# A change to a kernel

A Trainium2 kernel in raw Bass. Each change is traced through the code before it is run; then its result is given, and at the end why.

## The inputs

From the reference program:

~~~python
kernel_name = 'mk_gnn_ffn_d4_gnn_r32_64c004'
~~~

The reference program's inputs, by name, type and shape:

~~~text
x: float32 [3125, 256]
src: int32 [50000]
dst: int32 [50000]
edge_attr_4: float32 [50000, 4]
edge_attr_8: float32 [50000, 8]
L0_gnn_W: float32 [256, 256]
L0_gnn_a: float32 [512]
L0_ffn_router_w: float32 [32, 256]
L0_ffn_router_b: float32 [32]
L0_ffn_W1: float32 [32, 256, 64]
L0_ffn_b1: float32 [32, 64]
L0_ffn_W2: float32 [32, 64, 256]
L0_ffn_b2: float32 [32, 256]
L1_gnn_w1_s: float32 [64, 64]
L1_gnn_w1_v: float32 [64, 64]
L1_gnn_wsc_s: float32 [64, 64]
L1_gnn_wsc_v: float32 [64, 64]
L1_gnn_w2_s: float32 [128, 64]
L1_gnn_w2_v: float32 [128, 64]
L1_gnn_fc_w1: float32 [8, 64]
L1_gnn_fc_w2: float32 [64, 64]
L1_gnn_fc_w3: float32 [64, 256]
L1_gnn_g_s: float32 [64]
L1_gnn_g_v: float32 [64]
L1_ffn_router_w1: float32 [256, 128]
L1_ffn_router_b1: float32 [128]
L1_ffn_router_w2: float32 [128, 6]
L1_ffn_router_b2: float32 [6]
L1_ffn_expert_w1: float32 [6, 256, 256]
L1_ffn_expert_b1: float32 [6, 256]
L1_ffn_expert_w2: float32 [6, 256, 256]
L1_ffn_expert_b2: float32 [6, 256]
L1_ffn_expert_w3: float32 [6, 256, 256]
L1_ffn_expert_b3: float32 [6, 256]
L2_gnn_Wq: float32 [256, 256]
L2_gnn_bq: float32 [256]
L2_gnn_Wk: float32 [256, 256]
L2_gnn_bk: float32 [256]
L2_gnn_Wv: float32 [256, 256]
L2_gnn_bv: float32 [256]
L2_gnn_Wo: float32 [256, 256]
L2_gnn_bo: float32 [256]
L2_gnn_W1: float32 [256, 512]
L2_gnn_b1: float32 [512]
L2_gnn_W2: float32 [512, 256]
L2_gnn_b2: float32 [256]
L2_gnn_g1: float32 [256]
L2_gnn_be1: float32 [256]
L2_gnn_g2: float32 [256]
L2_gnn_be2: float32 [256]
L2_ffn_Wr: float32 [256, 8]
L2_ffn_br: float32 [8]
L2_ffn_W1: float32 [8, 256, 256]
L2_ffn_b1: float32 [8, 256]
L2_ffn_g1: float32 [8, 256]
L2_ffn_be1: float32 [8, 256]
L2_ffn_m1: float32 [8, 256]
L2_ffn_v1: float32 [8, 256]
L2_ffn_W2: float32 [8, 256, 256]
L2_ffn_b2: float32 [8, 256]
L2_ffn_g2: float32 [8, 256]
L2_ffn_be2: float32 [8, 256]
L2_ffn_m2: float32 [8, 256]
L2_ffn_v2: float32 [8, 256]
L2_ffn_Wo: float32 [8, 256, 256]
L2_ffn_bo: float32 [8, 256]
L3_gnn_W: float32 [4, 256, 64]
L3_gnn_att: float32 [4, 128]
L3_ffn_router_w: float32 [8, 256]
L3_ffn_w1: float32 [8, 256, 256]
L3_ffn_b1: float32 [8, 256]
L3_ffn_w2: float32 [8, 256, 256]
L3_ffn_b2: float32 [8, 256]
~~~

## The kernel

This version passes the check below. Parts that the changes do not touch are left out, as marked.

~~~python
from collections import namedtuple
from contextlib import ExitStack
import concourse.bass as bass
from concourse import mybir
FP = mybir.dt.float32
BF = mybir.dt.bfloat16
F16 = mybir.dt.float16
I32 = mybir.dt.int32
U32 = mybir.dt.uint32
ALU = mybir.AluOpType
ACT = mybir.ActivationFunctionType
AX = mybir.AxisListType
# ... lines 13 to 15 left out
NT = 25
# ... lines 17 to 33 left out
        self.sem, self.base, self.n, self.step = sem, base, n, step
    def at(self, i):
        return self.sem, self.base + (i + 1) * self.step
# ... lines 37 to 41 left out
        self.marks = marks
    def sem(self, i):
        return self.marks[i % len(self.marks)].sem
    def at(self, i):
        return self.marks[i % len(self.marks)].at(i // len(self.marks))
# ... lines 47 to 51 left out
        self.sem, self.n = sem, 0
    def up(self):
        self.n += 1
        return self.sem
    def now(self):
        return self.sem, self.n
def due(i, lag, n):
    return [i - lag] if 0 <= i - lag < n else []
def build(nc, A, out, stop=8):
    ctx = ExitStack()
    with ctx:
# ... lines 63 to 67 left out
        def marks(name, n, step=1):
            if name not in counted:
                counted[name] = [ctx.enter_context(nc.semaphore(name)), 0]
            m = Marks(counted[name][0], counted[name][1], n, step)
            counted[name][1] += n * step
            return m
        def ring(name, buffers, n, transfers=1, first=0):
            return Ring([marks(f"{name}{first + b}", len(range(b, n, buffers)), 16 * transfers) for b in range(buffers)])
        P, V, S, Q = [Own(ctx.enter_context(nc.semaphore(f"own_{n}"))) for n in ("pe", "dve", "act", "pool")]
        X = sb("X", [128, NT, D])
# ... lines 78 to 89 left out
        mv = sb("mv", [128, NT, 2])
        eps = sb("eps", [128, 3])
        TAF = sb("TAF", [128, NH])
        rstd = sb("rstd", [128, NT])
# ... lines 94 to 127 left out
        PB = [ctx.enter_context(nc.psum_tensor(f"PB{i}", [128, 512], FP)) for i in range(8)]
# ... lines 129 to 150 left out
        made = marks("made", 1)
# ... lines 152 to 154 left out
        def setup():
            ici = XNT[:, 1, NP_ - NC:NP_].bitcast(I32)
            def pool(e):
# ... lines 158 to 168 left out
                e.iota(ici, pattern=[[1, NC]], base=0, channel_multiplier=0).then_inc(made.sem, 1)
                e.wait_ge(*consts.last)
            def dve(e):
                e.memset(ones[:, :], 1.0)
                e.memset(onesb[:, :], 1.0)
                e.memset(eps[:, 0:1], 1e-5)
                e.memset(eps[:, 1:2], 1e-3)
                e.memset(eps[:, 2:3], NOBODY)
                e.memset(X[:, NT - 1, :], 0.0)
                e.wait_ge(*made.last)
# ... lines 179 to 193 left out
        def rank(T, n, E, table, ntt, bits, pos=None, scratch=None):
# ... lines 195 to 202 left out
            W = region([128, n])
# ... lines 204 to 297 left out
        late = {}
        def tile_stats(e, t):
            if t == 0:
                late["layer"] = late.get("layer", -1) + 1
            head = late.get(("head", late["layer"]))
            e.bn_stats(out=stats[:, t, :], in_=X[:, t, :]).then_inc(V.up(), 1)
            bn[t] = V.now()
            if t:
                e.wait_ge(*bn[t - 1])
                m = e.bn_aggr(out=mv[:, t - 1, :], in_=stats[:, t - 1, :])
                if head and t % 5 == 0:
                    m.then_inc(head.norm.moments.sem, 1)
                else:
                    m.then_inc(V.up(), 1)
            if head and t >= head.LAG:
                head.dve_normal(e, t - head.LAG)
        class Norm:
# ... lines 315 to 320 stand in the diff
                self.dve_rstd(e)
            def dve_rstd(self, e):
                e.wait_ge(*self.deviations.last)
                e.reciprocal(rstd[:, :], rstd[:, :]).then_inc(V.up(), 1)
                e.wait_ge(*V.now())
            def act(self, e, scale=1.0):
# ... lines 327 to 338 stand in the diff
                    m = e.activation(waste[:, t, :], src[:, t, :], ACT.Copy, scale=1.0 / D, accum_out=mv[:, t, 0:1])
                m.then_inc(S.up(), 1)
                e.wait_ge(*S.now())
                for t in range(NT):
                    m = e.activation(waste[:, t, :], src[:, t, :], ACT.Square, bias=mv[:, t, 0:1], scale=-1.0,
                                     accum_out=mv[:, t, 1:2])
                m.then_inc(self.moments.sem, 1)
                self.act(e, 1.0 / D)
        def normal(e, dst, src, t):
            return e.tensor_scalar(dst, src[:, t, :], mv[:, t, 0:1], rstd[:, t:t + 1], ALU.subtract, ALU.mult)
        class Turns:
            def __init__(self, xn, nb, bank=0, names=("rows", "turned", "xnt")):
                self.xn, self.nb, self.bank = xn, nb, bank
                self.norm = None
# ... lines 353 to 370 left out
            def act(self, e, t):
                if self.norm:
                    self.norm.act_part(e, t)
                e.wait_ge(*self.turned.at(t))
                e.activation(XNT[:, :, t * 128:(t + 1) * 128],
                             PB[self.bank + t % 2][:, 0:256].rearrange("p (k n) -> p k n", k=2), ACT.Copy).then_inc(self.xnt.sem, 1)
            def act_affine(self, e, t, gc, bc):
                e.wait_ge(*self.turned.at(t))
                e.activation(XNT[:, 0, t * 128:(t + 1) * 128], PB[self.bank + t % 2][:, 0:128], ACT.Identity,
                             bias=bc[:, 0:1], scale=gc[:, 0:1])
                e.activation(XNT[:, 1, t * 128:(t + 1) * 128], PB[self.bank + t % 2][:, 128:256], ACT.Identity,
                             bias=bc[:, 1:2], scale=gc[:, 1:2]).then_inc(self.xnt.sem, 1)
        class Head:
            LAG = 7
            def __init__(self, layer, norm, turns):
                self.norm, self.turns = norm, turns
                turns.norm = norm
                late["head", layer] = self
            def dve_normal(self, e, t):
                if t % 5 == 0:
                    of = slice(t, t + 5)
                    e.wait_ge(*self.norm.deviations.at(t // 5))
                    e.reciprocal(rstd[:, of], rstd[:, of]).then_inc(V.up(), 1)
                    e.wait_ge(*V.now())
                normal(e, self.turns.xn[:, t, :], X, t).then_inc(self.turns.rows.sem, 1)
            def dve_last(self, e):
                e.wait_ge(*bn[NT - 1])
                e.bn_aggr(out=mv[:, NT - 1, :], in_=stats[:, NT - 1, :]).then_inc(self.norm.moments.sem, 1)
# ... lines 399 to 402 left out
        class Sort:
# ... lines 404 to 568 left out
            def act_move(self, e, c):
# ... lines 570 to 576 left out
                for k in range(2):
                    m = e.activation(self.L[:, c % self.RB, k, :], self.lanes[:, b % 2, j, :], ACT.Copy,
                                     scale=self.N2[:, c, k:k + 1])
# ... lines 580 to 602 left out
        class Fine:
            BLOCKS, ROWS, ROUNDS = 4, NC // 4, 16
            def __init__(self, turn_bank, back_bank):
# ... lines 606 to 613 left out
                self.taken = marks("selected", 1)
# ... lines 615 to 628 left out
            def dve_take(self, e):
                n, KT = self.ROWS, self.KT
                e.wait_ge(*self.turned.last)
                e.tensor_copy(KT[0:n].rearrange("p b l -> p (b l)"), PB[self.bank][0:n, :]).then_inc(self.taken.sem, 1)
                self.at = [self.taken.last] * self.BLOCKS
# ... lines 634 to 664 left out
        def l0_gnn():
            K, O = [region([128, EC], I32) for _ in range(2)]
# ... lines 667 to 686 left out
            mixed = marks("mixed", 1)
            wx = marks("wx", 1)
            norm = Norm()
# ... lines 690 to 763 left out
            def pe_project(e):
# ... lines 765 to 769 left out
                m.then_inc(mixed.sem, 1)
# ... lines 771 to 784 left out
            def act_project(e):
                norm.act_all(e, X, xflat.rearrange("p (t d) -> p t d", d=D))
                for i in range(NT + 2):
# ... lines 788 to 791 left out
                    for t in due(i, 2, NT):
# ... lines 793 to 796 left out
                        e.activation(hb[:, t % 4, 0:257], PB[2 + t % 2][:, 0:257], ACT.Copy).then_inc(h_kept.sem, 1)
            def dve_project(e):
                e.wait_ge(*mixed.last)
# ... lines 800 to 811 left out
            GB, OB, TB, EB = 6, 9, 3, 4
# ... lines 813 to 837 left out
            x_done = marks("x_done", NT)
# ... lines 839 to 923 left out
            def act_edges(e):
                e.wait_ge(*cleared.last)
                for i in range(SG + 10):
                    for g in due(i, 8, SG):
# ... lines 928 to 931 left out
                        for j in range(G):
                            m = e.activation(msg[:, g % 2, j, 0:258], Gt[:, g % GB, j, :], ACT.Copy,
                                             scale=ev[:, g % EB, j:j + 1])
                            if j % 2:
                                m.then_inc(weighed.sem, 1)
                    for g in due(i, 7, SG):
                        e.wait_ge(*leaked.at(g))
                        e.activation(ev[:, g % EB, :], lr[:, g % EB, :], ACT.Exp, scale=-1.0).then_inc(weight.sem, 1)
                    for g in due(i, 3, SG):
# ... lines 941 to 943 left out
                        e.activation(OHT[:, g % TB, :], PB[g % 2][:, :], ACT.Copy).then_inc(oht_kept.sem, 1)
                    act_dst(e, i)
                e.wait_ge(*rowsums.last)
                for t in range(NT):
                    e.activation(ACC[:, t, 0:256], ACC[:, t, 0:256], ACT.Relu, scale=rs[:, t:t + 1]).then_inc(scaled.sem, 1)
            def dve_edges(e):
# ... lines 950 to 981 left out
                e.reciprocal(rs, rs).then_inc(rowsums.sem, 1)
                for t in range(NT):
                    e.wait_ge(*scaled.at(t))
                    e.tensor_tensor(X[:, t, :], X[:, t, :], ACC[:, t, 0:256], ALU.add).then_inc(x_done.sem, 1)
                    e.wait_ge(*x_done.at(t))
# ... lines 987 to 1013 left out
        class LinearRouter:
# ... lines 1015 to 1024 left out
            def sp(self, e):
                e.dma_start(self.w, halves_of(self.weight)).then_inc(self.weights.sem, 16)
                if self.b is not None:
                    e.dma_start(self.b, self.bias.partition_broadcast(128)).then_inc(self.weights.sem, 16)
# ... lines 1029 to 1060 left out
        class HiddenRouter:
# ... lines 1062 to 1097 left out
            def act(self, e, turns):
                for i in range(NT + 4):
# ... lines 1100 to 1103 left out
                    for g in (g for g in range(7) if i == min(NT, 4 * g + 4) + 1):
                        n0, n1 = g * 512, min(NP_, (g + 1) * 512)
                        e.wait_ge(*self.hidden.at(g))
                        e.activation(self.rh[:, n0:n1], PB[2 + g % 2][:, 0:n1 - n0], ACT.Relu,
                                     bias=self.b1).then_inc(self.hidden_kept.sem, 1)
# ... lines 1109 to 1114 left out
        class Softmax:
# ... lines 1116 to 1121 left out
            def dve(self, e, lgt):
# ... lines 1123 to 1129 left out
                e.reciprocal(mx, mx).then_inc(V.up(), 1)
# ... lines 1131 to 1155 left out
        class TwoBySoftmax:
# ... lines 1157 to 1161 left out
            def dve(self, e, lgt, top, ix, rw):
# ... lines 1163 to 1169 left out
                e.reciprocal(rw[:, 0, :], d).then_inc(V.up(), 1)
# ... lines 1171 to 1177 left out
        class TwoByShare:
# ... lines 1179 to 1181 left out
            def dve(self, e, lgt, top, ix, rw):
# ... lines 1183 to 1189 left out
                e.reciprocal(d, d).then_inc(V.up(), 1)
# ... lines 1191 to 1196 left out
        def routed(begun, E, K, NS, dims, W, B, columns, func, router, choose, keep=False, fine=None, last=False,
                   head=None):
# ... lines 1199 to 1227 left out
            norm = Norm(5 if head else 1)
            turns = Turns(xs, NT)
            if head:
                head = Head(layer, norm, turns)
# ... lines 1232 to 1239 left out
            assert not head or not low or cur[0] <= at
# ... lines 1241 to 1250 left out
            made = marks("relued", NS)
            stored = ring("gathered" if direct else "rec_in", YB, NS, first=NB)
            returned = ring("rec_in", 5, 5, 2) if direct else ring("gathered", 4, NT)
            x_done = marks("x_done", NT, K)
            def x_at(n):
                return x_done.sem, x_done.base + n + 1
# ... lines 1257 to 1268 left out
            def sp(e):
                if head:
# ... lines 1271 to 1273 left out
                if not head:
# ... lines 1275 to 1293 left out
                else:
                    e.wait_ge(*rows_out.last)
                    for i in range(NS + 2 * top_l + 4):
                        for s in due(i, 2 * top_l + 4, NS):
                            e.wait_ge(*made.at(s))
# ... lines 1299 to 1303 left out
            def pe(e):
                if not head:
# ... lines 1306 to 1312 left out
                if fine:
                    e.wait_ge(*fine.taken.last)
# ... lines 1315 to 1317 left out
                for i in range(NS + 2 * top_l + 3):
                    for s in due(i, 2 * top_l + 2, NS):
                        tile = tile_of(e, f"pe{top_l}", TTR, s, E)
                        e.wait_ge(*hidden[top_l - 1].at(s))
                        if s >= 2:
                            e.wait_ge(*made.at(s - 2))
# ... lines 1324 to 1349 left out
                if fine:
                    e.wait_ge(*made.last)
                    fine.pe_back(e)
            def act(e):
                if not head:
                    e.wait_ge(*begun.last)
                    norm.act(e)
# ... lines 1357 to 1362 left out
                for i in range(NS + 2 * top_l + 2):
                    for l in range(top_l - 1, -1, -1):
                        w = min(128, dims[l + 1])
                        for s in due(i, 2 * l + 3, NS):
# ... lines 1367 to 1370 left out
                            for c in range(halves(l + 1)):
                                m = e.activation(aT[l + 1][0:w, s % 2, c * 128:(c + 1) * 128],
                                                 PB[2 + 2 * l + s % 2][0:w, c * 128:(c + 1) * 128], func,
                                                 bias=Bc[l][:, bass.ds(tile * halves(l + 1) + c, 1)])
                            m.then_inc(hidden[l].sem, 1)
                    for s in due(i, 1, NS):
# ... lines 1377 to 1379 left out
                        e.activation(aT[0][:, s % 2, :], PB[s % 2][:, 0:256], ACT.Copy).then_inc(flips_kept.sem, 1)
                if direct:
                    results_back(e, 1)
            def dve(e):
                e.wait_ge(*begun.last)
                e.memset(lgt, NOBODY).then_inc(V.up(), 1)
                if head:
                    head.dve_last(e)
                else:
                    norm.dve_last(e)
# ... lines 1390 to 1412 left out
                for i in range(NS + 2 * top_l + 1):
                    for s in due(i, 2 * top_l + 1, NS):
# ... lines 1415 to 1423 left out
                        m.then_inc(made.sem, 1)
# ... lines 1425 to 1441 left out
                for t in range(NT):
                    if direct and t % 5 == 0:
                        e.wait_ge(*returned.at(t // 5))
                    for k in range(K):
# ... lines 1446 to 1450 left out
                        if K == 1:
                            e.tensor_tensor(X[:, t, :], X[:, t, :], xs[:, n % 4, :], ALU.add).then_inc(x_done.sem, 1)
                        else:
                            e.scalar_tensor_tensor(out=X[:, t, :], in0=back[k][:, t, :], scalar=rw[:, k, t:t + 1],
                                                   in1=X[:, t, :], op0=ALU.mult, op1=ALU.add).then_inc(x_done.sem, 1)
                    if not last:
                        e.wait_ge(*x_done.at(t))
                        tile_stats(e, t)
            def pool(e):
                if direct:
# ... lines 1461 to 1464 left out
                    for i in range(NS + 2 * top_l + 4):
                        for s in due(i, 2 * top_l + 4, NS):
                            e.wait_ge(*made.at(s))
# ... lines 1468 to 1498 left out
            return Stage(pe, dve, act, pool, sp), x_done
        class Inverse:
            STEP = 5
            def __init__(self, n, NS, pos, spare):
# ... lines 1503 to 1515 left out
                self.late = region([128, NS])
# ... lines 1517 to 1528 left out
            def act(self, e):
                e.wait_ge(*self.split.last)
                e.wait_ge(*self.columned.last)
                e.activation(self.where[:, :, 1, :], self.where[:, :, 1, :], ACT.Copy, scale=self.own).then_inc(self.owned.sem, 1)
            def dve(self, e):
# ... lines 1534 to 1559 left out
                e.tensor_scalar(self.late, high, NT + 0.5, -float(NP_), ALU.is_gt, ALU.mult).then_inc(V.up(), 1)
                e.wait_ge(*V.now())
                e.scalar_tensor_tensor(out=self.none, in0=self.row, scalar=-128.0, in1=self.none, op0=ALU.add, op1=ALU.add)
                e.scalar_tensor_tensor(out=self.late, in0=self.row, scalar=-128.0, in1=self.late, op0=ALU.add,
                                       op1=ALU.add).then_inc(V.up(), 1)
                e.wait_ge(*V.now())
                e.tensor_scalar(self.late, self.late, 0.0, None, ALU.max)
                e.tensor_copy(self.to, self.none).then_inc(V.up(), 1)
                e.wait_ge(*V.now())
                e.tensor_copy(self.source, self.late).then_inc(self.found.sem, 1)
# ... lines 1570 to 1581 left out
        def l1_ffn(begun):
            return routed(begun, 6, 2, 55, [256] * 4, [A["L1_ffn_expert_w1"], A["L1_ffn_expert_w2"], A["L1_ffn_expert_w3"]],
                          A["L1_ffn_expert_b3"], [A["L1_ffn_expert_b1c"], A["L1_ffn_expert_b2c"]], ACT.Relu, HiddenRouter,
                          TwoBySoftmax(), fine=Fine(5, 7), head=(2, late["l1"], True))
        def l3_ffn(begun):
            router = lambda: LinearRouter(A["L3_ffn_rwT"], None, 8)
            return routed(begun, 8, 2, 57, [256] * 3, [A["L3_ffn_w1"], A["L3_ffn_w2"]], A["L3_ffn_b2"],
                          [A["L3_ffn_b1c"]], ACT.Gelu, router, TwoByShare(), keep=True, last=True,
                          head=(6, late["l3 rows"], False))
        def l1_gnn(begun):
# ... lines 1592 to 1598 left out
            gb = region([128, 256])
            dn = region([128, NT])
            AG = region([128, NT, 512])
            ss = region([128, 2, NT])
# ... lines 1603 to 1608 left out
            norm = Norm()
# ... lines 1610 to 1614 left out
            GB, OB, RB = 5, 3, 12
            AT = region([128, RB, G, 12])
# ... lines 1617 to 1646 left out
            ab = region([128, 2, 512])
            abT = region([128, 2, 512])
            sq = region([128, 2, 256])
            late["l1"] = BIG - NT * D - 2 * 128 - NP_ - 13
            assert cur[0] <= late["l1"]
            degrees = marks("degrees", 1)
            roots = marks("roots", 1)
            scaled = marks("scaled", NT)
            flipped = marks("flipped0", NT)
            flips_kept = marks("flips_kept0", NT)
# ... lines 1657 to 1663 stand in the diff
            def parts(ap):
                return ap[:, 0:64], ap[:, 64:256].rearrange("p (u d) -> p d u", d=3)
            def sp(e):
                e.wait_ge(*begun.last)
                e.wait_ge(*blanks.last)
                for W, ws, wv in ((Wy, "L1_gnn_w1_s", "L1_gnn_w1_v"), (Ws, "L1_gnn_wsc_s", "L1_gnn_wsc_v")):
                    for i in range(4):
                        h, k = i % 2, i // 2
                        e.dma_start(W[64 * h:64 * h + 64, k, 64 * h:64 * h + 64],
                                    A[ws if i == 0 else wv]).then_inc(weights.sem, 16)
# ... lines 1674 to 1679 left out
                e.dma_start(gb, A["L1_gnn_g"][0, :].partition_broadcast(128)).then_inc(weights.sem, 16)
# ... lines 1681 to 1712 left out
            def pe(e):
# ... lines 1714 to 1725 left out
                for i in range(SG + 13):
# ... lines 1727 to 1738 left out
                    for g in due(i, 9, SG):
# ... lines 1740 to 1742 left out
                        for h in range(2):
                            p = slice(64 * h, 64 * h + 64)
# ... lines 1745 to 1766 left out
                for i in range(NT + 4):
                    for t in due(i, 3, NT):
                        e.wait_ge(*flips_kept.at(t))
                        if t >= 2:
                            e.wait_ge(*taken.at(t - 2))
# ... lines 1772 to 1778 left out
                        m.then_inc(mixed.sem, 1)
# ... lines 1780 to 1786 left out
            def act(e):
                e.wait_ge(*begun.last)
                norm.act(e)
                for t in range(NT):
                    turns.act(e, t)
                for t in range(NT):
# ... lines 1793 to 1795 left out
                    e.activation(hb[:, t % 4, :], PB[2 + t % 2][:, 0:256], ACT.Copy).then_inc(y_kept.sem, 1)
                for end in tab_out.ends:
                    e.wait_ge(*end)
                for i in range(SG + 13):
                    for g in due(i, 11, SG):
                        e.wait_ge(*es_w.at(g))
                        m_ = M[:, g % 3, :, 128:512].rearrange("p g (d h u) -> p g d h u", d=3, h=2)
                        for j in range(G):
                            for d in range(3):
                                m = e.activation(m_[:, j, d, 0, :], tB[:, g % 2, j, :], ACT.Copy,
                                                 scale=AT[:, g % RB, j, 1 + d:2 + d])
                        m.then_inc(spread.sem, 1)
                    for g in due(i, 10, SG):
                        if g >= 3:
                            e.wait_ge(*product.at(g - 3))
                        for h in range(2):
                            e.wait_ge(*w_done[h].at(g))
                            for j in range(2):
                                c = 2 * h + j
                                e.activation(Wt[:, g % 3, c, 0:128], PB[3 + h][:, j * 256:j * 256 + 128], ACT.Copy,
                                             scale=AT[:, g % RB, c, 0:1])
                                m = e.activation(Wt[:, g % 3, c, 128:256], PB[3 + h][:, j * 256 + 128:j * 256 + 256], ACT.Copy)
                            m.then_inc(w_kept.sem, 1)
                    for g in due(i, 8, SG):
                        e.wait_ge(*h2_done.at(g))
                        if g >= 2:
                            e.wait_ge(*w_done[1].at(g - 2))
                        e.activation(h2[:, g % 2, :], PB[2][:, 0:256], ACT.Silu, scale=0.125).then_inc(h2_kept.sem, 1)
                    for g in due(i, 6, SG):
                        e.wait_ge(*h1_done.at(g))
                        if g >= 2:
                            e.wait_ge(*h2_done.at(g - 2))
                        e.activation(h1[:, g % 2, :], PB[1][:, 0:256], ACT.Silu, scale=8.0 ** -0.5).then_inc(h1_kept.sem, 1)
                    for g in due(i, 4, SG):
                        e.wait_ge(*at_turned.at(g))
                        if g >= 2:
                            e.wait_ge(*h1_done.at(g - 2))
# ... lines 1833 to 1839 stand in the diff
                            e.wait_ge(*squared.at(t - 1))
# ... lines 1841 to 1854 stand in the diff
                    e.memset(t, 0.0)
                e.memset(f2, 0.0).then_inc(blanks.sem, 1)
                e.memset(AG, 0.0)
                norm.dve_last(e)
                e.wait_ge(*weights.last)
                e.tensor_scalar(Wy, Wy, 0.125, None, ALU.mult)
                e.tensor_scalar(Ws, Ws, 0.125, None, ALU.mult)
                e.tensor_scalar(f3, f3, 0.125, None, ALU.mult).then_inc(V.up(), 1)
                e.wait_ge(*V.now())
                e.tensor_scalar(f3[:, 192:256], f3[:, 192:256], 0.5773502691896258, None, ALU.mult).then_inc(wy.sem, 1)
                for t in range(NT):
                    turns.dve_free(e, t)
                    s, v = parts(X[:, t, :])
                    e.tensor_scalar(xn[:, t % 4, 0:64], s, mv[:, t, 0:1], rstd[:, t:t + 1], ALU.subtract, ALU.mult)
                    e.tensor_scalar(xn[:, t % 4, 64:256].rearrange("p (d u) -> p d u", d=3), v,
                                    mv[:, t, 0:1], rstd[:, t:t + 1], ALU.subtract, ALU.mult).then_inc(turns.rows.sem, 1)
# ... lines 1871 to 1906 left out
                        e.tensor_tensor(mm_[:, :, 64:128], tS, w[:, :, 192:256], ALU.mult).then_inc(product.sem, 1)
                    for g in due(i, 11, SG):
                        e.wait_ge(*rec_in.at(g))
                        if g >= OB:
                            e.wait_ge(*summed.at(g - OB))
                        for j in range(G):
                            m = e.tensor_scalar(OH[:, g % OB, j, :], iota[:, :], SK[:, g * G + j:g * G + j + 1], None, ALU.is_equal)
                        m.then_inc(onehot.sem, 1)
                e.wait_ge(*added.last)
                e.tensor_scalar(dn, DEG[:, :], 1.0, None, ALU.max).then_inc(degrees.sem, 1)
# ... lines 1917 to 1945 stand in the diff
            return [k] if r == 0 and 0 <= k < n else []
        Lags = namedtuple("Lags", "oh turn oht side tl scan back split node top edge shift msg total add")
        class Attention:
            H, R = 2, 8
            def __init__(self, ACC, OB, TB, lags, banks):
                H, R = self.H, self.R
                self.ACC, self.OB, self.TB, self.lags = ACC, OB, TB, lags
                self.C = C = H * R
                self.S = -(-NH // R)
                self.OHB = region([128, OB, G, 128], BF)
# ... lines 1956 to 2059 left out
            def dve(self, e, logits, values, v_in):
                L, R, S = self.lags, self.R, self.S
                for i in range(NH + L.add + 1):
                    for n in turn(i, L.add, 1, NH):
                        self.add(e, n)
                    logits(e, i)
                    for s in turn(i, L.scan, R, S):
                        self.scan(e, s)
                    for s in turn(i, L.split, R, S):
# ... lines 2069 to 2074 left out
                    for s in turn(i, L.top, R, S):
                        self.maximum(e, s)
                    for p in turn(i, L.oh, 4, NG // 2):
# ... lines 2078 to 2086 left out
                    for s in turn(i, L.split, R, S):
# ... lines 2088 to 2091 left out
                    for s in turn(i, L.top, R, S):
# ... lines 2093 to 2096 left out
                    for g in turn(i, L.msg, 2, NG):
# ... lines 2098 to 2107 left out
                    for s in turn(i, L.top, R, S):
# ... lines 2109 to 2112 left out
                    for s in turn(i, L.shift, R, S):
# ... lines 2114 to 2189 left out
            def dve_shares(self, e, into, done):
# ... lines 2191 to 2198 left out
                e.reciprocal(into, den).then_inc(done.sem, 1)
# ... lines 2200 to 2211 left out
            def pe(self, e, edge_side):
                L, R, S, C = self.lags, self.R, self.S, self.C
                e.wait_ge(*self.prepared.last)
                for i in range(NH + L.total + 1):
                    for s in turn(i, L.tl, R, S):
# ... lines 2217 to 2223 left out
                    for s in turn(i, L.back, R, S):
# ... lines 2225 to 2227 left out
                    for s in turn(i, L.node, R, S):
# ... lines 2229 to 2236 left out
                    for s in turn(i, L.edge, R, S):
# ... lines 2238 to 2243 left out
                    for n in turn(i, L.total, 1, NH):
                        self.total(e, n)
                    for p in turn(i, L.turn, 4, NG // 2):
# ... lines 2247 to 2253 left out
                    for n in turn(i, L.side, 1, NH):
# ... lines 2255 to 2257 left out
            def act(self, e, values, v_in):
                L, R, S = self.lags, self.R, self.S
                e.wait_ge(*self.prepared.last)
                for i in range(NH + L.add + 1):
                    for p in turn(i, L.oht, 4, NG // 2):
# ... lines 2263 to 2267 left out
                        e.activation(self.OHT[:, b:b + 2, :].rearrange("p b n -> p (b n)"), self.OTP,
                                     ACT.Copy).then_inc(self.oht_kept.sem, 1)
                    for g in turn(i, L.msg, 2, NG):
# ... lines 2271 to 2276 left out
                        e.activation(self.OH[:, g % 2], self.OHB[:, g % self.OB], ACT.Copy).then_inc(self.widened.sem, 1)
                        for j in (2, 3):
                            for h in range(4):
                                d = slice(65 * h, 65 * h + 65)
                                m = e.activation(self.msg[:, g % 2, j, d], values(g)[:, j, d], ACT.Copy,
                                                 scale=self.W[:, s % 2, c + j, h:h + 1])
                        m.then_inc(self.weighed3.sem, 1)
                    for n in turn(i, L.add, 1, NH):
# ... lines 2285 to 2288 left out
                        e.activation(self.ACC[:, bass.ds(tile, 1), :], self.AR[:, n % 3, :].unsqueeze(1),
                                     ACT.Copy).then_inc(self.kept.sem, 1)
                    for s in turn(i, L.split, R, S):
# ... lines 2292 to 2295 left out
                        e.activation(self.PC[:, s % 2, 0:n, 0:4], self.BK[:, 0:4 * n].rearrange("p (c h) -> p c h", h=4),
                                     ACT.Copy).then_inc(self.high.sem, 1)
                        e.wait_ge(*self.rested.at(s))
                        e.activation(self.PC[:, s % 2, 0:n, 4:8], self.rest[:, 0:n], ACT.Copy).then_inc(self.middle.sem, 1)
                    for s in turn(i, L.top, R, S):
# ... lines 2301 to 2304 left out
                        e.activation(self.MXP[:, s % 2, 0:n, 0:4], self.nodes(self.MX[:, s % 2], s).rearrange("p h c -> p c h"),
                                     ACT.Copy).then_inc(self.max_high.sem, 1)
# ... lines 2307 to 2311 left out
                        e.activation(self.MXP[:, s % 2, 0:n, 4:8], self.rest[:, 0:n], ACT.Copy).then_inc(self.max_middle.sem, 1)
                    for s in turn(i, L.shift, R, S):
# ... lines 2314 to 2327 left out
        def l2_gnn(begun):
# ... lines 2329 to 2338 left out
            att = Attention(ACC, 12, 10, Lags(oh=1, turn=3, oht=4, side=SIDE, tl=16, scan=16, back=17, split=17, node=18, top=19,
# ... lines 2340 to 2346 left out
            W = region([128, 2, 768])
# ... lines 2348 to 2356 left out
            norm, norm_h = Norm(), Norm()
# ... lines 2358 to 2392 left out
            moments = marks("moments", 7)
            deviations = marks("deviations", 7)
# ... lines 2395 to 2398 left out
            mixed = marks("mixed", NT)
            taken = marks("taken", NT)
# ... lines 2401 to 2404 left out
            x_done = marks("x_done", NT)
# ... lines 2406 to 2435 left out
            def pool(e):
# ... lines 2437 to 2451 left out
                for i in range(8):
# ... lines 2453 to 2458 left out
                    for g in due(i, 1, 7):
                        for t in GT[g]:
                            e.wait_ge(*taken.at(t))
# ... lines 2462 to 2477 left out
            def pe(e):
# ... lines 2479 to 2497 left out
                for i in range(9):
                    for g in due(i, 0, 7):
                        for t in GT[g]:
                            turns_a.pe_tile(e, t)
                        for t in GT[g]:
                            e.wait_ge(*turns_a.xnt.at(t))
                            if t >= 2:
                                e.wait_ge(*taken.at(t - 2))
# ... lines 2506 to 2508 left out
                            m.then_inc(mixed.sem, 1)
# ... lines 2510 to 2522 left out
                    for g in due(i, 2, 7):
                        e.wait_ge(*up_kept.at(4 * g + 3))
                        for t in GT[g]:
                            if t >= 2:
                                e.wait_ge(*x_done.at(t - 2))
# ... lines 2528 to 2532 left out
            def act(e):
                norm.act(e)
                e.wait_ge(*norm_h.moments.last)
                e.activation(sq, sq, ACT.Sqrt, bias=eps[:, 0:1], scale=1.0).then_inc(norm_h.deviations.sem, 1)
                e.wait_ge(*weights.last)
                for i in range(NT + 3):
                    for t in due(i, 0, NT):
                        turns.act_affine(e, t, cols[:, 0, :], cols[:, 1, :])
                    for t in due(i, 2, NT):
                        e.wait_ge(*q_whole.at(t))
                        e.activation(Q3[:, 0, t, :], qf[:, t % 4, :], ACT.Copy).then_inc(q_high.sem, 1)
                    for t in due(i, 3, NT):
                        e.wait_ge(*q_rest.at(t))
                        e.activation(Q3[:, 1, t, :], qt[:, t % 4, :], ACT.Copy).then_inc(q_middle.sem, 1)
# ... lines 2547 to 2552 left out
                for i in range(8):
                    for g in due(i, 0, 7):
                        for t in GT[g]:
                            turns_a.act(e, t)
                            e.activation(HN[:, t, :], X[:, t, :], ACT.Identity, bias=drop[:, t:t + 1],
                                         scale=dev[:, t:t + 1]).then_inc(normed.sem, 1)
# ... lines 2559 to 2561 left out
                    for g in due(i, 0, 7):
                        e.wait_ge(*moments.at(g))
                        e.activation(rstd[:, GT[g][0]:GT[g][-1] + 1], mv[:, GT[g][0]:GT[g][-1] + 1, 1], ACT.Sqrt,
                                     bias=eps[:, 0:1], scale=1.0).then_inc(deviations.sem, 1)
                    for g in due(i, 1, 7):
                        n0, n1 = g * 512, min(NP_, (g + 1) * 512)
                        for c in range(4):
# ... lines 2569 to 2571 left out
                            e.activation(hT[:, g % 2, c, 0:n1 - n0], PB[4 + c % 2][:, 0:n1 - n0], ACT.Relu,
                                         bias=b1c[:, c:c + 1]).then_inc(up_kept.sem, 1)
# ... lines 2574 to 2602 left out
            def dve(e):
                e.wait_ge(*begun.last)
                norm.dve_last(e)
                e.tensor_tensor(sq, rstd[:, :], rstd[:, :], ALU.mult).then_inc(V.up(), 1)
                e.wait_ge(*V.now())
                e.tensor_tensor(sq, sq, mv[:, :, 1], ALU.mult).then_inc(norm_h.moments.sem, 1)
                e.tensor_copy(mean, mv[:, :, 0])
                e.tensor_copy(dev, rstd[:, :]).then_inc(V.up(), 1)
                e.wait_ge(*V.now())
                e.wait_ge(*norm_h.deviations.last)
                e.reciprocal(sq, sq).then_inc(V.up(), 1)
                e.wait_ge(*V.now())
                e.tensor_tensor(rstd[:, :], rstd[:, :], sq, ALU.mult).then_inc(V.up(), 1)
# ... lines 2616 to 2660 left out
                for i in range(9):
# ... lines 2662 to 2664 left out
                    for g in due(i, 0, 7):
                        t0, t1 = GT[g][0], GT[g][-1] + 1
                        for t in GT[g]:
                            e.wait_ge(*based.at(t))
                            e.wait_ge(*mixed.at(t))
                            e.tensor_tensor(HN[:, t, :], HN[:, t, :], PB[2 + t % 2][:, 0:256], ALU.add).then_inc(taken.sem, 1)
                            e.wait_ge(*taken.at(t))
# ... lines 2672 to 2675 left out
                        m.then_inc(moments.sem, 1)
                        e.wait_ge(*deviations.at(g))
                        e.reciprocal(rstd[:, t0:t1], rstd[:, t0:t1]).then_inc(V.up(), 1)
# ... lines 2679 to 2682 left out
                    for g in due(i, 2, 7):
                        for t in GT[g]:
                            e.wait_ge(*residual.at(t))
                            e.wait_ge(*down.at(t))
                            e.tensor_tensor(X[:, t, :], X[:, t, :], PB[6 + t % 2][:, 0:256], ALU.add).then_inc(x_done.sem, 1)
                            e.wait_ge(*x_done.at(t))
                            tile_stats(e, t)
            return Stage(pe, dve, act, pool, sp), x_done
        def l2_ffn(begun):
# ... lines 2692 to 2697 left out
            W = [region([128, 2, 2, D]) for _ in range(3)]
# ... lines 2699 to 2706 left out
            norm = Norm()
# ... lines 2708 to 2729 left out
            x_done = Marks(added.sem, added.base + len(outs) - NT, NT, 1)
# ... lines 2731 to 2795 left out
            def act(e):
# ... lines 2797 to 2801 left out
                for i in range(NI + 1):
# ... lines 2803 to 2810 left out
                    for l, lag in ((1, 1), (0, 0)):
                        for j in due(i, lag, NI):
# ... lines 2813 to 2819 left out
                            for c in range(2):
                                col = 2 * x + c
                                e.wait_ge(up[l].sem, up[l].base + 2 * j + c + 1)
                                e.activation(hT[l][:, j % 2, c, 0:n], PB[2 * l + c][:, 0:n], ACT.Relu,
                                             bias=par[:, 5 * l, col:col + 1],
                                             scale=par[:, 5 * l + 4, col:col + 1]).then_inc(up_kept[l].sem, 1)
            def dve(e):
# ... lines 2827 to 2843 left out
                for i in range(NI + 2):
# ... lines 2845 to 2852 left out
                    if i < 7:
# ... lines 2854 to 2865 left out
                        e.reciprocal(M, M).then_inc(V.up(), 1)
# ... lines 2867 to 2889 left out
        def l3_gnn(begun):
# ... lines 2891 to 2907 left out
            x_done = marks("x_done", NT)
# ... lines 2909 to 2919 left out
            mixed = marks("mixed", 1)
            wx = marks("wx", 1)
            norm = Norm()
# ... lines 2923 to 2957 left out
            def pe_mixed(e):
# ... lines 2959 to 2964 left out
                m.then_inc(mixed.sem, 1)
# ... lines 2966 to 2974 left out
            def dve_mixed(e):
                e.wait_ge(*mixed.last)
# ... lines 2977 to 2996 left out
            def act(e):
                norm.act(e)
                for i in range(NT + 3):
                    for t in due(i, 0, NT):
                        turns.act(e, t)
                    for t in due(i, 3, NT):
# ... lines 3003 to 3005 left out
                        e.activation(vb[:, t % 4, 0:260].rearrange("p (h d) -> p h d", h=4)[:, :, 0:64],
                                     PB[2 + t % 3][:, 0:256].rearrange("p (h d) -> p h d", h=4),
                                     ACT.Copy).then_inc(z_kept.sem, 1)
# ... lines 3009 to 3144 left out
~~~

## The check

Each version is built for the chip and then run in the instruction-level simulator with its race detector on. The run must end, and the outputs must be finite and agree with the reference within bounds. A version can fail by a data race, a semaphore race, a deadlock, NaN or inf, wrong values, a read of memory that it has not written, or a refusal by the build. The simulator fills memory that was never written with NaN and refuses most reads of bytes that still belong to an earlier tile. The race detector takes semaphore waits and drains, with what follows from them, as order. Queue order serves between TensorE's matmuls and transposes, except in the row-tile case below; on another engine it does not order a compute instruction's write after an earlier compute instruction's read, whatever the distance. It also counts as data races, when nothing orders them, two engines on one PSUM bank and 32-partition quadrant, reads included; two matmuls from different row tiles of one tiling mode into one bank and quadrant; and two Pool instructions in which different Q7 cores both read or both write the same 16 partitions, the cores being counted from each operand's start partition. A wait on an engine's compute instruction covers its earlier compute instructions. Most reads of SBUF or PSUM bytes last written under another tensor's name are refused, padding included.

## Change 1, to the kernel above

~~~diff
--- before.py
+++ after.py
@@ -315,6 +315,7 @@
             def __init__(self, parts=1):
                 self.moments = marks("moments", parts)
                 self.deviations = marks("deviations", parts)
+                self.made = 0
             def dve_last(self, e):
                 e.wait_ge(*bn[NT - 1])
                 e.bn_aggr(out=mv[:, NT - 1, :], in_=stats[:, NT - 1, :]).then_inc(self.moments.sem, 1)
@@ -327,12 +328,15 @@
                 e.wait_ge(*self.moments.last)
                 e.activation(rstd[:, :], mv[:, :, 1], ACT.Sqrt, bias=eps[:, 0:1], scale=scale).then_inc(self.deviations.sem, 1)
             def act_part(self, e, t):
-                if t == 0 or (t % 5 == 3 and t < NT - 5):
-                    h = -(-t // 5)
-                    of = slice(5 * h, 5 * h + 5)
-                    e.wait_ge(*self.moments.at(h))
-                    e.activation(rstd[:, of], mv[:, of, 1], ACT.Sqrt, bias=eps[:, 0:1], scale=1.0).then_inc(
-                        self.deviations.sem, 1)
+                h = -(-t // 5)
+                if (t == 0 or (t % 5 == 3 and t < NT - 5)) and h >= self.made:
+                    self.act_five(e, h)
+            def act_five(self, e, h):
+                of = slice(5 * h, 5 * h + 5)
+                e.wait_ge(*self.moments.at(h))
+                e.activation(rstd[:, of], mv[:, of, 1], ACT.Sqrt, bias=eps[:, 0:1], scale=1.0).then_inc(
+                    self.deviations.sem, 1)
+                self.made = h + 1
             def act_all(self, e, src, waste):
                 e.wait_ge(*x_in.last)
                 for t in range(NT):
@@ -1657,7 +1661,7 @@
             mixed = marks("mixed", NT)
             taken = marks("taken", NT)
             squared = marks("squared", NT)
-            rms = marks("roots", 1)
+            rms = marks("roots", 5)
             x_done = marks("x_done", NT)
             def half(m, n):
                 return m.sem, m.base + n + 1
@@ -1833,7 +1837,9 @@
                         e.activation(aT[:, g % 2, :], PB[0][0:16, 0:256], ACT.Copy).then_inc(at_kept.sem, 1)
                 e.wait_ge(*degrees.last)
                 e.activation(dn, dn, ACT.Sqrt).then_inc(roots.sem, 1)
-                for i in range(NT + 6):
+                for i in range(NT + 7):
+                    for h in turn(i, 16, 5, 4):
+                        late["head", 2].norm.act_five(e, h)
                     for t in due(i, 5, NT):
                         e.wait_ge(*taken.at(t))
                         if t:
@@ -1841,14 +1847,20 @@
                         e.activation(sq[:, 0, 0:64], R[:, t, 0:64], ACT.Square, accum_out=ss[:, 0, t:t + 1])
                         e.activation(sq[:, 1, 0:192], R[:, t, 64:256], ACT.Square,
                                      accum_out=ss[:, 1, t:t + 1]).then_inc(squared.sem, 1)
+                        if t % 5 == 4:
+                            of = slice(t - 4, t + 1)
+                            e.wait_ge(*squared.at(t))
+                            e.activation(ss[:, 0, of], ss[:, 0, of], ACT.Sqrt, bias=eps[:, 0:1], scale=1.0 / 64)
+                            e.activation(ss[:, 1, of], ss[:, 1, of], ACT.Sqrt, bias=eps[:, 0:1],
+                                         scale=1.0 / 192).then_inc(rms.sem, 1)
+                    for t in due(i, 4, NT):
+                        e.wait_ge(*mixed.at(t))
+                        e.activation(R[:, t, :], PB[2 + t % 2][:, 0:256], ACT.Copy).then_inc(taken.sem, 1)
                     for t in due(i, 2, NT):
                         e.wait_ge(*flipped.at(t))
                         if t >= 2:
                             e.wait_ge(*mixed.at(t - 2))
                         e.activation(abT[:, t % 2, :], PB[t % 2][:, :], ACT.Copy).then_inc(flips_kept.sem, 1)
-                e.wait_ge(*squared.last)
-                e.activation(ss[:, 0, :], ss[:, 0, :], ACT.Sqrt, bias=eps[:, 0:1], scale=1.0 / 64)
-                e.activation(ss[:, 1, :], ss[:, 1, :], ACT.Sqrt, bias=eps[:, 0:1], scale=1.0 / 192).then_inc(rms.sem, 1)
             def dve(e):
                 e.wait_ge(*begun.last)
                 for t in (Wy, Ws, f1):
@@ -1917,29 +1929,27 @@
                 e.wait_ge(*roots.last)
                 e.reciprocal(dn, dn).then_inc(V.up(), 1)
                 e.wait_ge(*V.now())
-                for i in range(NT + 5):
-                    for t in due(i, 4, NT):
-                        e.wait_ge(*mixed.at(t))
-                        e.tensor_copy(R[:, t, :], PB[2 + t % 2][:, 0:256]).then_inc(taken.sem, 1)
+                for i in range(NT + 10):
                     for t in due(i, 0, NT):
                         if t >= 2:
                             e.wait_ge(*flipped.at(t - 2))
                         e.tensor_scalar(ab[:, t % 2, :], AG[:, t, :], dn[:, t:t + 1], 128.0 ** -0.5,
                                         ALU.mult, ALU.mult).then_inc(scaled.sem, 1)
-                e.wait_ge(*rms.last)
-                e.reciprocal(ss, ss).then_inc(V.up(), 1)
-                e.wait_ge(*V.now())
-                for t in range(NT):
-                    e.scalar_tensor_tensor(out=R[:, t, 0:64], in0=R[:, t, 0:64], scalar=ss[:, 0, t:t + 1],
-                                           in1=gb[:, 0:64], op0=ALU.mult, op1=ALU.mult)
-                    e.scalar_tensor_tensor(out=R[:, t, 64:256], in0=R[:, t, 64:256], scalar=ss[:, 1, t:t + 1],
-                                           in1=gb[:, 64:256], op0=ALU.mult, op1=ALU.mult).then_inc(V.up(), 1)
-                    s, v = parts(X[:, t, :])
-                    e.wait_ge(*V.now())
-                    e.tensor_tensor(s, s, R[:, t, 0:64], ALU.add)
-                    e.tensor_tensor(v, v, R[:, t, 64:256].rearrange("p (d u) -> p d u", d=3), ALU.add).then_inc(x_done.sem, 1)
-                    e.wait_ge(*x_done.at(t))
-                    tile_stats(e, t)
+                    for t in due(i, 10, NT):
+                        if t % 5 == 0:
+                            e.wait_ge(*rms.at(t // 5))
+                            e.reciprocal(ss[:, :, t:t + 5], ss[:, :, t:t + 5]).then_inc(V.up(), 1)
+                            e.wait_ge(*V.now())
+                        e.scalar_tensor_tensor(out=R[:, t, 0:64], in0=R[:, t, 0:64], scalar=ss[:, 0, t:t + 1],
+                                               in1=gb[:, 0:64], op0=ALU.mult, op1=ALU.mult)
+                        e.scalar_tensor_tensor(out=R[:, t, 64:256], in0=R[:, t, 64:256], scalar=ss[:, 1, t:t + 1],
+                                               in1=gb[:, 64:256], op0=ALU.mult, op1=ALU.mult).then_inc(V.up(), 1)
+                        s, v = parts(X[:, t, :])
+                        e.wait_ge(*V.now())
+                        e.tensor_tensor(s, s, R[:, t, 0:64], ALU.add)
+                        e.tensor_tensor(v, v, R[:, t, 64:256].rearrange("p (d u) -> p d u", d=3), ALU.add).then_inc(x_done.sem, 1)
+                        e.wait_ge(*x_done.at(t))
+                        tile_stats(e, t)
             return Stage(pe, dve, act, pool, sp), x_done
         def turn(i, lag, every, n):
             k, r = divmod(i - lag, every)
~~~

### Trace

1. Hunks in order.
- `Norm.__init__`: adds a Python counter `self.made = 0`.
- `act_part` / `act_five`: the Sqrt over five `rstd` columns moves to a method that waits `moments.at(h)`, increments `deviations` and sets `made`.
- `rms = marks("roots", 5)`: 5 counts instead of 1.
- ACT loop of `l1_gnn`: `NT + 7` = 32 trips. It adds `act_five` for the next layer's norm, a Sqrt per five tiles of `ss`, and the copy `PB[2 + t % 2]` → `R[:, t]` with `taken`. The final whole-`ss` Sqrt is removed.
- DVE loop: `NT + 10` = 35 trips. The `taken` copy is gone. The reciprocal of `ss`, the residual add and `tile_stats` enter the loop at lag 10, with waits on `rms.at(t // 5)`.

2. Can the names be resolved? `turn` is defined after `l1_gnn` but in the same `build`, and `act` is a nested function, called when its stage is issued. `late["head", 2]` is set by `Head.__init__` from `head=(2, ...)`. The DVE side already finds it with `late.get(("head", late["layer"]))` while issuing. Without that entry the passing kernel would never increment the head's moments 0 to 3. It therefore exists by issue time.

3. Which fives are made, and how often? `turn(i, 16, 5, 4)` gives h = 0, 1, 2, 3 at i = 16, 21, 26, 31, and 31 is the last trip. Then `made` = 4. In the next stage `act_part` at t = 0, 3, 8, 13 has h = 0 to 3, all below 4, so it skips. At t = 18, `-(-18 // 5)` = 4 and 18 < 20, so `act_five(4)` runs. That is five increments, matching `Norm(5)`. For the layer-6 head `made` starts at 0 and goes 0, 1, 2, 3, 4, each test `h >= self.made` true. The counts close.

4. ACT, trips by hand. At i = 2, `flips_kept(0)`. At i = 4, wait `mixed(0)`, copy to `R[:, 0]`, `taken(0)`, then `flips_kept(2)` after `mixed(0)`. At i = 5, wait `taken(0)`, issued one trip earlier, then Square. At i = 9, t = 4: Square, wait `squared(4)`, two Sqrts on `ss[:, 0, 0:5]` and `ss[:, 1, 0:5]`, `rms(0)`. At i = 29, t = 24: `rms(4)`. Is the read of `R` by the Square ordered after ACT's own write? `e.wait_ge(*taken.at(t))` closes it, and `squared.at(t)` closes the read of the accumulator columns. `sq` reuse is held by `squared.at(t - 1)`.

5. PE against ACT. PE's mix of t waits `flips_kept.at(t)` and `taken.at(t - 2)`. Mix(2) needs `taken(0)` (ACT i = 4) and `flips_kept(2)`, later in the same trip. ACT at i = 4 needs `mixed(0)`, which needs `flips_kept(0)` from i = 2. In general ACT trip i needs `mixed(i - 4)`, whose inputs are `flips_kept(i - 4)` (trip i - 2) and `taken(i - 6)` (trip i - 2), and `flipped(i - 2)`. The PE line for `flipped` is left out, but at lag 1 or 2 it stands behind mixes up to i - 3, whose inputs ACT issued by trip i - 1. No cycle.

6. DVE against ACT. DVE i = 10 issues `scaled(10)` and then waits `rms(0)`, from ACT i = 9. ACT i = 9 needs `flipped(7)`, hence `scaled(7)`. It is available. DVE i = 15, t = 5 waits `rms(1)` from ACT i = 14, which needs `scaled(12)`. Then `tile_stats(5)` increments moments 0. ACT i = 16 waits for that. DVE i = 17, t = 7 runs `dve_normal(0)`, waiting `deviations(0)` from ACT i = 16.

Could ACT be stuck before 16? Trip 15 needs `scaled(13)`, long issued. Middle: DVE i = 20 needs `rms(2)` from ACT 19; ACT 21 needs moments 1 from DVE 20; DVE 22 needs `deviations(1)` from ACT 21. Last: DVE 30 needs `rms(4)` from ACT 29; ACT 31 needs moments 3 from DVE 30 (t = 20); DVE 32 (t = 22) needs `deviations(3)`. DVE ends at i = 34, t = 24. Every wait points to something issued earlier, so there is no deadlock.

7. `taken` is now incremented by ACT, while `l2_gnn` increments its own `taken` on DVE. If both draw on one semaphore, can the increments mix? All 25 ACT increments precede `rms(4)`, and DVE waits for `rms.at(4)` before it leaves this stage. On the earlier side, ACT begins with `begun.last`. The counts stay separate. `roots.last` and `rms` share a semaphore, both from ACT, and `rms(0)` cannot occur before DVE has passed `roots.last`, since it depends on `scaled`.

8. `R` and `ss` on DVE. The in-place `scalar_tensor_tensor` on `R[:, t]` overwrites what ACT's Square reads. For t = 12, `rms.at(2)` was waited at t = 10, and it follows `squared(14)`. This covers Squares 10 to 14 and the copies. `ss[:, :, 10:15]` is inverted after that wait, and `V.now()` stands before its use as a scalar. ACT's later Squares write other `ss` columns. The removed `e.wait_ge(*mixed.at(t))` on DVE is replaced transitively through `taken` and `rms`.

9. What did the bytes of `R` hold earlier? Its declaration is left out. ACT's first write follows `mixed(0)`, which follows `scaled(0)`, which follows DVE's waits on `added.last` and `roots.last`. That reaches all edge-phase work on DVE and ACT. If it shares bytes with `AG`, tile t is written after `scaled(t)`. The printed chain gives ACT what it formerly gave DVE.

10. PSUM. ACT reads `PB[2 + t % 2]` and PE's next write there waits `taken(t)`; DVE no longer reads it. Now head rows appear early, so PE can enter the next stage once mix(24) is issued. Its turned tiles go to `Turns` with bank 0, so PB[0] and PB[1]. ACT's last reads there are finished, because mix(24) waited `flips_kept(24)`. Could the router's `PB[2 + g % 2]` meet ACT's copy of tiles 23 and 24? The router works on `XNT`, which ACT fills only after its own loop, so its matmuls need `xnt` from later ACT instructions. The conflict rule in the Trainium skill's PSUM page, per bank and quadrant, is kept. ACT's copy reads PSUM and writes SBUF, which that page allows.

11. Early writes by the head. `dve_normal(0)` now writes `xs[:, 0]` while mixes still run. Does `xs` overlap `ab`, `abT`, `AG` or the weights? `late["l1"]` leaves room for `NT * D` above it, and `assert cur[0] <= late["l1"]` keeps `ab`, `abT`, `AG` and the weights below. `XNT` is overwritten only after `turned(0)`, which PE issues after its last mix. The next stage's `sp` head lines are left out; what they wait on cannot be tested, though the router space is counted above `late["l1"]` too.

12. `rstd` and `mv`. `act_five(0)` writes `rstd[:, 0:5]`. The last readers are DVE's `xn` rows at the start of the stage, covered by ACT's wait on `moments.at(0)`, which a later DVE instruction increments, and ACT's own old write is long waited through. It reads `mv[:, 0:5, 1]`, whose last `bn_aggr` carries the moments increment. DVE's earlier ones are covered by it. `tile_stats(5)` onward writes only later columns. This closes.

13. Same-engine hazards on DVE: the Trainium skill's VectorE page warns that DRAIN does not protect read-after-write. Each pair here has a wait: reciprocal → `V.now()`, `R` → `V.now()`, X → `x_done.at(t)`. `ab[:, t % 2]` reuse waits `flipped.at(t - 2)`.

14. No fault is found. The riskiest new access is ACT's `act_five` inside the loop, a two-way handshake with DVE; it closes by moments 0 being issued at DVE trip 15 with only ACT trip 14 required. Next is `xs` written early; the assert keeps it off `ab`, `abT`, `AG` and the weights. The forecast is a pass, with the left-out `sp` and region lines as the remaining doubt.

Verdict before the run: it passes the check (chance of passing: 85 in 100).

### Result

The version passed the check. It also gave the right result on a Trainium2 chip.

## Why change 1 passed

A near version deadlocked:

~~~text
DeadlockException: Deadlock detected!
simulate(): machine quiescent with 18 timeline(s) still parked — deadlock:
  core 0 I-12178: parked on SemWait { wait: SyncWait { sync_type: semaphore, id: 166, ant_name: Some("scaled"), wait_mode: sem_ge_imm, wait_value: Some(44), wait_reg: None }, receive_overhead_ns: 12 }
  core 0 I-47591: parked on SemWait { wait: SyncWait { sync_type: semaphore, id: 139, ant_name: Some("deviations"), wait_mode: sem_ge_imm, wait_value: Some(4), wait_reg: None }, receive_overhead_ns: 7 }
[cut]
~~~

From that version to this one:

~~~diff
--- before.py
+++ after.py
@@ -316,4 +316,5 @@
                 self.moments = marks("moments", parts)
                 self.deviations = marks("deviations", parts)
+                self.made = 0
             def dve_last(self, e):
                 e.wait_ge(*bn[NT - 1])
@@ -328,10 +329,13 @@
                 e.activation(rstd[:, :], mv[:, :, 1], ACT.Sqrt, bias=eps[:, 0:1], scale=scale).then_inc(self.deviations.sem, 1)
             def act_part(self, e, t):
-                if t == 0 or (t % 5 == 3 and t < NT - 5):
-                    h = -(-t // 5)
-                    of = slice(5 * h, 5 * h + 5)
-                    e.wait_ge(*self.moments.at(h))
-                    e.activation(rstd[:, of], mv[:, of, 1], ACT.Sqrt, bias=eps[:, 0:1], scale=1.0).then_inc(
-                        self.deviations.sem, 1)
+                h = -(-t // 5)
+                if (t == 0 or (t % 5 == 3 and t < NT - 5)) and h >= self.made:
+                    self.act_five(e, h)
+            def act_five(self, e, h):
+                of = slice(5 * h, 5 * h + 5)
+                e.wait_ge(*self.moments.at(h))
+                e.activation(rstd[:, of], mv[:, of, 1], ACT.Sqrt, bias=eps[:, 0:1], scale=1.0).then_inc(
+                    self.deviations.sem, 1)
+                self.made = h + 1
             def act_all(self, e, src, waste):
                 e.wait_ge(*x_in.last)
@@ -1834,5 +1838,7 @@
                 e.wait_ge(*degrees.last)
                 e.activation(dn, dn, ACT.Sqrt).then_inc(roots.sem, 1)
-                for i in range(NT + 6):
+                for i in range(NT + 7):
+                    for h in turn(i, 16, 5, 4):
+                        late["head", 2].norm.act_five(e, h)
                     for t in due(i, 5, NT):
                         e.wait_ge(*taken.at(t))
~~~

The easiest place to break is the two-way dependence between DVE and ACT in the final loop of `l1_gnn`. `tile_stats(e, t)` now runs inside the DVE loop, and at t = 7, trip 17, it calls `dve_normal` for tile 0, which waits `deviations.at(0)`.

In the near version only `act_part` raises that count. ACT issues it in the next stage, after its whole `l1_gnn` loop. By trip 17 DVE has issued `scaled` for tiles 0 to 17, so tile 18 never comes, and ACT cannot finish its loop.

The message fits: "scaled" parked at 44 is 25 + 18 + 1, and "deviations" at 4 is 3 + 1. The bases 25 and 3, and DVE and PE as the parked engines, are likely; the message names neither engine.

`for h in turn(i, 16, 5, 4)` with `act_five(e, h)` puts the Sqrt at ACT trips 16, 21, 26 and 31. Moments 0 comes from DVE trip 15, which needs only ACT trip 14. DVE trips 17, 22, 27 and 32 then find their deviations. `h >= self.made` keeps `act_part` from repeating fives 0 to 3, so the total stays five. The rule, that an in-order queue cannot reach an increment placed behind a wait depending on it, follows from the code and the message.

The trace in hindsight. The forecast was right. Step 6 decided it: moments from DVE trips 15, 20, 25 and 30, Sqrts at ACT trips 16, 21, 26 and 31, and consumers at DVE trips 17, 22, 27 and 32 form no cycle. Step 3's five increments recount correctly.

Step 12 is false in "`tile_stats(5)` onward writes only later columns": `tile_stats(5)` writes `mv[:, 4, :]`, inside the five, and that `bn_aggr` carries the increment ACT waits for; only `tile_stats(6)` onward writes later columns.

Steps 5, 9 and 11 rested partly on left-out lines: the PE lag, the place of `R`, and the router space and `sp` waits. The simulator pass settles these doubts for the simulator, and the chip run gave the right result.

To carry over. When per-tile work containing a wait on another engine is moved into a pipelined loop, check that the other engine issues the matching increment inside its own loop, before any wait that needs later trips of the first, and that its old place does not issue it again.
